# Cross-attention score units reordered by key half, with the stacked-key reload and its semaphores split per half

A Trainium2 kernel in raw Bass, reviewed for correctness before it was run.

## The reference

~~~python
import numpy as np
import jax
import jax.numpy as jnp
def _softmax(x, axis=-1):
    return jax.nn.softmax(x, axis=axis)
def _gelu(x):
    return jax.nn.gelu(x, approximate=True)
def _silu(x):
    return jax.nn.silu(x)
def _sigmoid(x):
    return jax.nn.sigmoid(x)
def _layernorm(x, axis=-1, eps=1e-05):
    m = jnp.mean(x, axis=axis, keepdims=True)
    v = jnp.var(x, axis=axis, keepdims=True)
    return (x - m) / jnp.sqrt(v + eps)
def _scatter_add(tgt, idx, src, axis=0):
    return tgt.at[idx].add(src)
def _segment_sum(src, seg, n):
    return jax.ops.segment_sum(src, seg, n)
kernel_name = 'mk_perceiver_d1_seqx_r4_88277a'
def setup_inputs(seed: int=0):
    np.random.seed(seed)
    _w = jnp.asarray
    def _rec_inputs():
        import jax
        import jax.numpy as jnp
        _rk = jax.random.key(seed)
        x = 7.22e-05 + 1 * jax.random.normal(jax.random.fold_in(_rk, 1), (1, 128, 256), jnp.float32)
        _lenS = 128 - jax.random.randint(jax.random.fold_in(_rk, 7), (1,), 0, max(1, 128 // 4) + 1, jnp.int32)
        _lenS2 = 12544 - jax.random.randint(jax.random.fold_in(_rk, 8), (1,), 0, max(1, 12544 // 4) + 1, jnp.int32)
        _ctx_1024P = jax.random.normal(jax.random.fold_in(_rk, 11), (1, 16, 256), jnp.float32)
        _ctx_1024c = jax.random.dirichlet(jax.random.fold_in(_rk, 511), 0.3 * jnp.ones((16,), jnp.float32), (1, 12544))
        _ctx_1024t = jnp.einsum('bsk,bkd->bsd', _ctx_1024c, _ctx_1024P)
        _ctx_1024t = _ctx_1024t * jax.lax.rsqrt(jnp.mean(jnp.square(_ctx_1024t)) + 1e-12) * 0.953939
        ctx_1024 = 4.13588e-05 + 0.999923 * (_ctx_1024t + 0.3 * jax.random.normal(jax.random.fold_in(_rk, 611), (1, 12544, 256), jnp.float32))
        _validS = jnp.arange(128)[None, :] < _lenS[:, None]
        _validS2 = jnp.arange(12544)[None, :] < _lenS2[:, None]
        _causal = jnp.tril(jnp.ones((128, 128), dtype=bool))
        mask_BxSxS2_bf0 = jnp.logical_not(jnp.ones((1, 128, 12544), dtype=bool))
        return (x, ctx_1024, mask_BxSxS2_bf0)
    x, ctx_1024, mask_BxSxS2_bf0 = _rec_inputs()
    def _L0_xattn_setup():
        import jax, jax.numpy as jnp
        import numpy as np
        N_HEAD = 16
        D_MODEL = 256
        D_HEAD = D_MODEL // N_HEAD
        NEG_FILL = -10000000.0
        key = jax.random.key(seed)
        ks = jax.random.split(key, 10)
        B, S = (4, 512)
        scale = 1.0 / np.sqrt(D_MODEL)
        inp = {'q': jax.random.normal(ks[0], (B, S, D_MODEL), jnp.float32), 'k': jax.random.normal(ks[1], (B, S, D_MODEL), jnp.float32), 'v': jax.random.normal(ks[2], (B, S, D_MODEL), jnp.float32), 'attention_mask': jnp.zeros((B, S, S), dtype=bool), 'Wq': jax.random.normal(ks[3], (D_MODEL, D_MODEL), jnp.float32) * scale, 'bq': jnp.zeros((D_MODEL,), jnp.float32), 'Wk': jax.random.normal(ks[4], (D_MODEL, D_MODEL), jnp.float32) * scale, 'bk': jnp.zeros((D_MODEL,), jnp.float32), 'Wv': jax.random.normal(ks[5], (D_MODEL, D_MODEL), jnp.float32) * scale, 'bv': jnp.zeros((D_MODEL,), jnp.float32)}
        return inp
    _L0_xattn_all = _L0_xattn_setup()
    _L0_xattn_in = {k: v for k, v in _L0_xattn_all.items() if k in ('Wq', 'bq', 'Wk', 'bk', 'Wv', 'bv')}
    del _L0_xattn_all
    def _L0_attn_setup():
        import math
        import jax, jax.numpy as jnp
        import numpy as np
        B, S, D, H = (2, 512, 256, 16)
        HD = D // H
        key = jax.random.key(seed)
        k1, k2, k3 = jax.random.split(key, 3)
        h = jax.random.normal(k1, (B, S, D), dtype=jnp.float32)
        Wqvk = jax.random.normal(k2, (D, 3 * D), dtype=jnp.float32) * (1.0 / math.sqrt(D))
        Wo = jax.random.normal(k3, (D, D), dtype=jnp.float32) * (1.0 / math.sqrt(D))
        return {'h': h, 'Wqvk': Wqvk, 'Wo': Wo}
    _L0_attn_all = _L0_attn_setup()
    _L0_attn_in = {k: v for k, v in _L0_attn_all.items() if k in ('Wqvk', 'Wo')}
    del _L0_attn_all
    def _L0_ffn_setup():
        import jax, jax.numpy as jnp
        import numpy as np
        BLOCK = 32
        W_BITS = 4
        ACT_BITS = 16
        def act_qdq(x):
            qmax = 2.0 ** (ACT_BITS - 1) - 1.0
            scale = jnp.maximum(jnp.max(jnp.abs(x)) / qmax, 1e-12)
            return jnp.clip(jnp.round(x / scale), -qmax - 1.0, qmax) * scale
        def fixed_qdq_u16(x):
            scale = 1.0 / 65536.0
            return jnp.clip(jnp.round(x / scale), 0.0, 65535.0) * scale
        def lpbq_dequant(w):
            O, I = w.shape
            qmax = 2.0 ** (W_BITS - 1) - 1.0
            wb = w.reshape(O, I // BLOCK, BLOCK)
            s = jnp.maximum(jnp.max(jnp.abs(wb), axis=-1, keepdims=True) / qmax, 1e-12)
            wq = jnp.clip(jnp.round(wb / s), -qmax - 1.0, qmax) * s
            return wq.reshape(O, I)
        key = jax.random.key(seed)
        k1, k2, k3, k4 = jax.random.split(key, 4)
        B, S, H, I = (2, 1024, 256, 768)
        x = jax.random.normal(k1, (B, S, H), jnp.float32)
        w_gate = jax.random.normal(k2, (I, H), jnp.float32) * 0.02
        w_up = jax.random.normal(k3, (I, H), jnp.float32) * 0.02
        w_down = jax.random.normal(k4, (H, I), jnp.float32) * 0.02
        return {'x': x, 'w_gate': w_gate, 'w_up': w_up, 'w_down': w_down}
    _L0_ffn_all = _L0_ffn_setup()
    _L0_ffn_in = {k: v for k, v in _L0_ffn_all.items() if k in ('w_gate', 'w_up', 'w_down')}
    del _L0_ffn_all
    return {'x': x, 'ctx_1024': ctx_1024, 'mask_BxSxS2_bf0': mask_BxSxS2_bf0, 'L0_xattn_Wq': _L0_xattn_in['Wq'], 'L0_xattn_bq': _L0_xattn_in['bq'], 'L0_xattn_Wk': _L0_xattn_in['Wk'], 'L0_xattn_bk': _L0_xattn_in['bk'], 'L0_xattn_Wv': _L0_xattn_in['Wv'], 'L0_xattn_bv': _L0_xattn_in['bv'], 'L0_attn_Wqvk': _L0_attn_in['Wqvk'], 'L0_attn_Wo': _L0_attn_in['Wo'], 'L0_ffn_w_gate': _L0_ffn_in['w_gate'], 'L0_ffn_w_up': _L0_ffn_in['w_up'], 'L0_ffn_w_down': _L0_ffn_in['w_down']}
def reference(x, ctx_1024, mask_BxSxS2_bf0, L0_xattn_Wq, L0_xattn_bq, L0_xattn_Wk, L0_xattn_bk, L0_xattn_Wv, L0_xattn_bv, L0_attn_Wqvk, L0_attn_Wo, L0_ffn_w_gate, L0_ffn_w_up, L0_ffn_w_down):
    import jax
    import jax.numpy as jnp
    def _L0_xattn_ref(q, k, v, attention_mask, Wq, bq, Wk, bk, Wv, bv):
        import jax, jax.numpy as jnp
        import numpy as np
        N_HEAD = 16
        D_MODEL = 256
        D_HEAD = D_MODEL // N_HEAD
        NEG_FILL = -10000000.0
        B, Sq, _ = q.shape
        Sk = k.shape[1]
        qh = (q @ Wq.T + bq).reshape(B, Sq, N_HEAD, D_HEAD)
        kh = (k @ Wk.T + bk).reshape(B, Sk, N_HEAD, D_HEAD)
        vh = (v @ Wv.T + bv).reshape(B, Sk, N_HEAD, D_HEAD)
        scores = jnp.einsum('bqhd,bkhd->bhqk', qh, kh) / np.sqrt(D_HEAD)
        scores = jnp.where(attention_mask[:, None, :, :], NEG_FILL, scores)
        probs = jax.nn.softmax(scores, axis=-1)
        out = jnp.einsum('bhqk,bkhd->bqhd', probs, vh)
        return out.reshape(B, Sq, N_HEAD * D_HEAD)
    def _L0_attn_ref(h, Wqvk, Wo):
        import math
        import jax, jax.numpy as jnp
        import numpy as np
        B, S, D, H = (2, 512, 256, 16)
        HD = D // H
        b, s, d = h.shape
        qvk = (h @ Wqvk).reshape(b, s, 3, H, HD)
        q, v, k = (qvk[:, :, 0], qvk[:, :, 1], qvk[:, :, 2])
        scores = jnp.einsum('bshi,bthi->bsth', q, k)
        mask = jnp.where(jnp.arange(s)[None, :] > jnp.arange(s)[:, None], jnp.float32(-jnp.inf), jnp.float32(0.0))
        scores = scores + mask[None, :, :, None]
        scores = scores / math.sqrt(d)
        weights = jax.nn.softmax(scores, axis=2)
        wv = jnp.einsum('bsth,bthi->bshi', weights, v).reshape(b, s, d)
        return wv @ Wo
    def _L0_ffn_ref(x, w_gate, w_up, w_down):
        import jax, jax.numpy as jnp
        import numpy as np
        BLOCK = 32
        W_BITS = 4
        ACT_BITS = 16
        def act_qdq(x):
            qmax = 2.0 ** (ACT_BITS - 1) - 1.0
            scale = jnp.maximum(jnp.max(jnp.abs(x)) / qmax, 1e-12)
            return jnp.clip(jnp.round(x / scale), -qmax - 1.0, qmax) * scale
        def fixed_qdq_u16(x):
            scale = 1.0 / 65536.0
            return jnp.clip(jnp.round(x / scale), 0.0, 65535.0) * scale
        def lpbq_dequant(w):
            O, I = w.shape
            qmax = 2.0 ** (W_BITS - 1) - 1.0
            wb = w.reshape(O, I // BLOCK, BLOCK)
            s = jnp.maximum(jnp.max(jnp.abs(wb), axis=-1, keepdims=True) / qmax, 1e-12)
            wq = jnp.clip(jnp.round(wb / s), -qmax - 1.0, qmax) * s
            return wq.reshape(O, I)
        x = act_qdq(x)
        up = act_qdq(x @ lpbq_dequant(w_up).T)
        gate = act_qdq(x @ lpbq_dequant(w_gate).T)
        sig = fixed_qdq_u16(jax.nn.sigmoid(gate))
        gate = act_qdq(gate * sig)
        o = act_qdq(gate * up)
        return o @ lpbq_dequant(w_down).T
    x = x + _L0_xattn_ref(_layernorm(x, axis=-1), ctx_1024, ctx_1024, mask_BxSxS2_bf0, L0_xattn_Wq, L0_xattn_bq, L0_xattn_Wk, L0_xattn_bk, L0_xattn_Wv, L0_xattn_bv)
    x = x + _L0_attn_ref(_layernorm(x, axis=-1), L0_attn_Wqvk, L0_attn_Wo)
    x = x + _L0_ffn_ref(_layernorm(x, axis=-1), L0_ffn_w_gate, L0_ffn_w_up, L0_ffn_w_down)
    return x
_drawn_inputs = setup_inputs
def setup_inputs(seed=0):
    import zlib
    import numpy as np
    out = dict(_drawn_inputs(seed))
    spreads = {'L0_xattn_bq': (0.0, 0.338), 'L0_xattn_bk': (0.0, 0.8), 'L0_xattn_bv': (0.0, 0.1)}
    factors = {}
    for name, (base, spread) in spreads.items():
        noise = np.random.default_rng([zlib.crc32(name.encode()), seed]).standard_normal(out[name].shape)
        drawn = base * np.exp(spread * noise) if base else spread * noise
        out[name] = jnp.asarray(drawn.astype(out[name].dtype))
    for name, factor in factors.items():
        out[name] = (out[name] * factor).astype(out[name].dtype)
    return out
~~~

## The kernel before

This version passed the check below.

Parts that the change does not touch are left out, as marked.

~~~python
import concourse.bass as bass
from concourse import mybir
from contextlib import ExitStack
H = 16
HD = 16
D = H * HD
Q = 128
SK = 12544
F = 768
P = 128
DC = D // P
KT = SK // P
T = 7
NB = KT // T
BK = T * P
HK = BK // 2
HT = H // DC
PR = H // 2
SLOTS = 3
STRIDE = SLOTS + 1
SR = 96
VW = HD + 1
TILE_ROWS = P // 4
PAIR_ROWS = P // 2
MAX_ROWS = (32, 96)
NG = H // 2
PIECES = 4
UP = (6, 8)
GROUPS = [range(g + w * UP[0], g + UP[0] + w * UP[1]) for g in range(0, T * PR, sum(UP)) for w in range(2)]
UNITS = len(GROUPS)
SLOTS_P = 4
V_TILES = [range(t, min(t + 2, T)) for t in range(0, T, 2)]
NV = len(V_TILES)
PROJECTIONS = (("k", 0, 0), None, ("v", 0), None, ("k", 0, 1), None, ("v", 1), None,
               ("k", 1, 0), None, ("v", 2), None, ("k", 1, 1), None, ("v", 3), None)
ROOT_GUESS = 1597463007.0
LEAST = -3.0e38
MAGIC = 12582912.0
TILE_PARTS = (slice(0, 1), slice(1, 3), slice(3, 6))
EPS = 1e-5
BIG = -float(2 ** 60)
BLOCK = 32
FT = F // P
FH = F // 2
LAG = NG // 2
PREPARE_SLOT = 9
WARM_FIRST = 9
WARM_OPEN = 2
WARM_FOLD = 23
WARM_PASS = 5
WARM_SELF = (0, 0, 0, 1)
WARM = (14, 10, 7, 8, 9, 13, 6, 2)
def perceiver_layer(nc: bass.Bass, x_d, ctx_d, maskn_d, maskt_d, wqn_d, wqr_d, bqn_d, bqr_d, wk_d, bk_d, wv_d, bv_d,
# ... lines 54 to 56 left out
    ALU, ACT, AX = mybir.AluOpType, mybir.ActivationFunctionType, mybir.AxisListType
    k_hi_d = nc.dram_tensor("k_hi_scratch", [NB, DC, P, BK], f32, kind="Internal").ap()
    k_lo_d = nc.dram_tensor("k_lo_scratch", [NB, DC, P, BK], f32, kind="Internal").ap()
    v_d = nc.dram_tensor("v_scratch", [NB, P, T * H * VW], f32, kind="Internal").ap()
    with ExitStack() as stack_of_contexts:
        enter = stack_of_contexts.enter_context
        def sb(name, shape, dt=f32):
            return enter(nc.sbuf_tensor(name, shape, dt))
        def sem(name):
            return enter(nc.semaphore(name))
# ... lines 67 to 72 left out
        WN = 3 * DC * F
# ... lines 74 to 77 left out
        k_lo = sb("k_lo", [P, DC, BK], f32r)
        k_stack = sb("k_stack", [P, 2, PR, BK], f32r)
        ctx_parts = k_stack[:, 1, :, :].rearrange("p (b c l) k -> p b c l k", b=2, c=2)
        ctx_hi, ctx_lo = ctx_parts[:, :, 0], ctx_parts[:, :, 1]
        middle = sb("middle", [P, 4 * 8 * Q])
        mask_all = middle[:, 0:SK // 4].bitcast(i32)
        probs = [area[:, n * UP[0] * 2 * Q:(UP[0] + n * UP[1]) * 2 * Q] for area in (middle, late) for n in range(2)]
        v_in = sb("v_in", [P, 2 * T * H * VW])
        v_ring = v_in[:, :].rearrange("p (b t h w) -> p b t h w", b=2, t=T, h=H)
        w_kv = v_in[:, 2 * PR * Q:2 * PR * Q + 2 * DC * D]
        q_pair = sb("q_pair", [P, 2, DC, Q], f32r)
        q_stack = sb("q_stack", [P, PR, 2, Q], f32r)
        down_w = sb("down_w", [P, FT * D])
        wqn = sb("wqn", [P, DC, D])
# ... lines 92 to 127 left out
        w_rec = sb("w_rec", [P, WN // BLOCK])
        ps_a = enter(nc.psum_tensor("ps_a", [P, 7, 512], f32))
        ps_k = enter(nc.psum_tensor("ps_k", [P, 512], f32))
        ps_v = ps_a[:, 6, :]
        UNIT_BANK = (0, UP[0] // 2)
        attended = ps_k[:, :]
        ps_x = ps_a[:, 4, :]
        flipped_banks = (ps_a[:, 4, :], ps_a[:, 5, :], ps_v, ps_k[:, :])
        wk_in, wv_in, w_high, eyes_set = sem("wk_in"), sem("wv_in"), sem("w_high"), sem("eyes_set")
        x_in, eye_in, wqn_in, bq_in, masks_in, rows_in = (
            sem(n) for n in ("x_in", "eye_in", "wqn_in", "bq_in", "masks_in", "rows_in"))
        bk_in, bv_in, causal_in, attn_w_in, ffn_w_in = (
            sem(n) for n in ("bk_in", "bv_in", "causal_in", "attn_w_in", "ffn_w_in"))
        mask_all_in = [sem(f"mask_all_in{i}") for i in range(2)]
        first_in = [sem(f"first_in{i}") for i in range(2)]
        ctx_in = [sem(f"ctx_in{i}") for i in range(2)]
        mask_in = [sem(f"mask_in{i}") for i in range(2)]
        mask_t_in = [sem(f"mask_t_in{i}") for i in range(2)]
        hi_stored = [[sem(f"hi_stored{i}{m}") for m in range(DC)] for i in range(2)]
        lo_stored = [sem(f"lo_stored{m}") for m in range(DC)]
        v_stored = [sem(f"v_stored{i}") for i in range(2)]
        stack_in = [sem(f"stack_in{i}") for i in range(2)]
        v_back = [sem(f"v_back{i}") for i in range(2)]
        out_stored = sem("out_stored")
        consts_set, row_mask_clear, rows_ready, x3_ready, bias_ready, eye_spread = (
            sem(n) for n in ("consts_set", "row_mask_clear", "rows_ready", "x3_ready", "bias_ready", "eye_spread"))
        ctx_hi_ready, ctx_split, w_split = sem("ctx_hi_ready"), sem("ctx_split"), sem("w_split")
        shared_scored = sem("shared_scored")
        max_copied, run_taken = sem("max_copied"), sem("run_taken")
        k_projected, v_projected, v_evacuated = (sem(n) for n in ("k_projected", "v_projected", "v_evacuated"))
        hi_ready, lo_ready = sem("hi_ready"), sem("lo_ready")
        max_scored, max_taken = sem("max_scored"), sem("max_taken")
        row_max_ready, max_rows_ready = sem("row_max_ready"), sem("max_rows_ready")
        first_rows_set, second_rows_set = sem("first_rows_set"), sem("second_rows_set")
        scored, exp_done, prob_slots_free = (sem(n) for n in ("scored", "exp_done", "prob_slots_free"))
        q_ready, q_projected, q_copied, q_spread = sem("q_ready"), sem("q_projected"), sem("q_copied"), sem("q_spread")
        normed, transposed, transposed_copied = sem("normed"), sem("transposed"), sem("transposed_copied")
        flag_asked, flag_summed, flag_ready = sem("flag_asked"), sem("flag_summed"), sem("flag_ready")
        sums_copied, sums_turned = sem("sums_copied"), sem("sums_turned")
        weights_ready = sem("weights_ready")
        q2_projected, k2_projected, v2_projected, q2_copied, k2_copied, v2_copied = (
            sem(n) for n in ("q2_projected", "k2_projected", "v2_projected", "q2_copied", "k2_copied", "v2_copied"))
        self_scored, self_max_ready, self_lowered, self_exp, self_attended, self_copied, self_turned = (
# ... lines 171 to 185 left out
        ffn_wt = w_raw[:, DC * F:].rearrange("p (w c o) -> p w c o", w=2, c=DC)
        eye_4 = down_w[:, 0:STRIDE * P]
        down_wt = down_w[:, :].rearrange("p (t o) -> p t o", t=FT)
        q2_split = late[:, 0:2 * D].rearrange("p (e m q) -> p e m q", e=2, m=DC)
# ... lines 190 to 193 left out
        sig = late[:, 2 * F:3 * F]
        qr = v_in[:, 0:PR * Q].rearrange("p (a q) -> p a q", a=PR)
        qh = v_in[:, PR * Q:2 * PR * Q].rearrange("p (a q) -> p a q", a=PR)
        hidden = late[:, 3 * F:4 * F]
        gate_size = middle[:, 0:F]
# ... lines 199 to 202 left out
        def group_heads(u):
            m, e, n = u // 4, u // 2 % 2, u % 2
            rows = ((2, 3), (0, 1)) if n == 0 else ((0, 1), (2, 3))
            return [[(j, m * HT + 2 * j + e) for j in part] for part in rows]
        def copied_rows(u):
            return running[:, 2 * (u ^ 1):2 * (u ^ 1) + 2, :]
        def pair_scores(u, w):
            bank = w * (2 + 2 * (u % 2))
            return ps_a[:, bank:bank + 2, 0:HK]
        def cell(u, k, ab):
            if UP[u % 2] == 8:
                return 2 * ab + k // 4, k % 4
            if ab == 0:
                return (1, k) if k < 2 else (0, k - 2)
            return (2, k) if k < 4 else (1, k - 2)
        def max_rows(ab, part):
            row, a = MAX_ROWS[ab], part * PR // 2
            return (q_stack[row:row + 1, a:a + PR // 2, ab, :],
                    ps_a[row:row + 1, 3 + 2 * part:5 + 2 * part, :].rearrange("p n (a b q) -> p (n a) b q", a=2, b=2)[:, :, ab, :])
        def scored_in(slot):
            u = slot // 2
            return (1, u + LAG) if u < LAG else (0, u - LAG)
        block = enter(nc.Block())
        @block.sync
        def _(sp):
# ... lines 228 to 243 left out
            sp.wait_ge(row_mask_clear, 1)
            for slot in range(1, STRIDE):
                sp.dma_start(row_mask[slot::STRIDE, 0:2], pairmask_d[0:2 * HD, :]).then_inc(rows_in, 16)
            sp.dma_start(row_mask[SLOTS::STRIDE, 2:4], pairmask_d[0:2 * HD, :]).then_inc(rows_in, 16)
            sp.dma_start(ctx_bufs[1], ctx_d[1]).then_inc(ctx_in[1], 16)
            sp.dma_start(bv[:], bv_d).then_inc(bv_in, 16)
            sp.dma_start(wqvk[:], wqvk_d).then_inc(attn_w_in, 16)
            sp.dma_start(wo[:], wo_d).then_inc(attn_w_in, 16)
            def load(s, par):
                sp.wait_ge(ctx_split, (s - 1) * PIECES)
                sp.dma_start(ctx_bufs[par], ctx_d[s]).then_inc(ctx_in[par], 16)
            def store_keys(s, par, m):
                sp.wait_ge(hi_ready, (s * DC + m + 1) * 2)
                sp.dma_start(k_hi_d[s, m], k_hi[:, par, m, :].bitcast(f32)).then_inc(hi_stored[par][m], 16)
                sp.wait_ge(lo_ready, (s * DC + m + 1) * 2)
                sp.dma_start(k_lo_d[s, m], k_lo[:, m, :].bitcast(f32)).then_inc(lo_stored[m], 16)
            def store_values(s, par):
                sp.wait_ge(v_evacuated, s * NV + NV)
                sp.dma_start(v_d[s], v_new[:, par].rearrange("p t h w -> p (t h w)")).then_inc(v_stored[par], 16)
            with sp.Fori(1, NB // 2) as i:
                for par in range(2):
                    s = i * 2 - 2 + par
                    load(s + 2, par)
                    store_keys(s, par, 0)
                    store_keys(s, par, 1)
                    store_values(s, par)
            def load_keys(b, par):
                for m in range(DC):
                    for slot in range(1, STRIDE):
                        src = (k_lo_d if slot == 2 else k_hi_d)[b, m]
                        sp.dma_start(k_stack[slot::STRIDE, par, m * PR // 2:(m + 1) * PR // 2, :].bitcast(f32),
                                     src.rearrange("(p r) k -> r p k", r=2 * HD)).then_inc(stack_in[par], 16)
            def load_values(b, par):
                sp.dma_start(v_in[:, par * T * H * VW:(par + 1) * T * H * VW], v_d[b]).then_inc(v_back[par], 16)
            def wait_keys_stored(b):
                for m in range(DC):
                    sp.wait_ge(hi_stored[b][m], 16)
                    sp.wait_ge(lo_stored[m], 16 * (b + 1))
            wait_keys_stored(0)
            load_keys(0, 0)
            for par in range(2):
                for m in range(DC):
                    store_keys(NB - 2 + par, par, m)
                store_values(NB - 2 + par, par)
            sp.wait_ge(w_split, 2)
            sp.wait_ge(q_spread, 8)
            sp.wait_ge(v_stored[0], 16)
            load_values(0, 0)
            wait_keys_stored(1)
            sp.wait_ge(consts_set, 9)
            load_keys(1, 1)
            sp.wait_ge(v_stored[1], 16)
            load_values(1, 1)
            for m in range(DC):
                for par in range(2):
                    sp.wait_ge(hi_stored[par][m], 16 * NB // 2)
                sp.wait_ge(lo_stored[m], 16 * NB)
            for par in range(2):
                sp.wait_ge(v_stored[par], 16 * NB // 2)
            sp.wait_ge(lo_ready, NB * DC * 2)
            sp.wait_ge(row_max_ready, NB + 1)
            sp.dma_start(w_raw[:, 0:DC * F], wup_d).then_inc(ffn_w_in, 16)
            sp.dma_start(w_raw[:, DC * F:2 * DC * F], wgate_d).then_inc(ffn_w_in, 16)
            sp.dma_start(w_raw[:, 2 * DC * F:], wdown_d).then_inc(ffn_w_in, 16)
            with sp.Fori(1, NB // 2) as i:
                for par in range(2):
                    b = i * 2 + par
                    sp.wait_ge(scored, (b - 1) * UNITS)
                    load_keys(b, par)
                    sp.wait_ge(prob_slots_free, (b - 1) * UNITS + SLOTS_P)
                    load_values(b, par)
            sp.wait_ge(out_stored, 16)
        @block.gpsimd
        def _(pool):
            fills = ((zeros_b[:], 0.0),
                     (v_new.rearrange("p b t h w -> p (b t h) w")[:, :, HD:VW], 1.0),
                     (ones_c[:], 1.0), (magic[:, 0:1], MAGIC), (magic[:, 1:2], -MAGIC), (magic[:, 2:3], EPS),
                     (k_stack[:, 0, 0:PR // 2, :].bitcast(f32), 1.0),
                     (k_stack[:, 0, PR // 2:, :].bitcast(f32), 1.0))
            for n, (fill, value) in enumerate(fills[:-2]):
                nc.gpsimd.memset(fill, value).then_inc(consts_set, 1)
                pool.wait_ge(consts_set, n + 1)
            def split_context(s, par, first):
                for n in range(PIECES):
                    pool.wait_ge(ctx_hi_ready, s * PIECES + n + 1)
                    if not first:
                        pool.wait_ge(run_taken, (s - 2) * NG + LAG + 2 * n)
                    c, half = n // 2, slice(n % 2 * HK, (n % 2 + 1) * HK)
                    nc.gpsimd.tensor_tensor(ctx_lo[:, par, c, half], ctx_bufs[par][:, c * BK:(c + 1) * BK][:, half],
                                            ctx_hi[:, par, c, half].bitcast(f32), ALU.subtract).then_inc(ctx_split, 1)
            def load_rows(s, par, first):
# ... lines 335 to 337 left out
                pool.dma_start(mask_b[:, par, :], maskn_d[s].bitcast(u8)).then_inc(mask_in[par], 16)
            def spread_queries(ab):
                nc.gpsimd.tensor_scalar(q_stack[:, :, ab, :], qr, row_mask[:, ab:ab + 1], 1.0, ALU.mult,
                                        ALU.mult).then_inc(q_spread, 1)
                nc.gpsimd.tensor_scalar(qh, qr, row_mask[:, 2 + ab:3 + ab], 1.0, ALU.mult, ALU.mult).then_inc(q_spread, 1)
                pool.wait_ge(q_spread, 4 * ab + 1)
                nc.gpsimd.tensor_scalar(q_stack[:, :, ab, :], q_stack[:, :, ab, :].bitcast(f32), row_mask[:, 4:5], 1.0,
                                        ALU.mult, ALU.mult).then_inc(q_spread, 1)
                pool.wait_ge(q_spread, 4 * ab + 3)
                nc.gpsimd.tensor_tensor(q_stack[:, :, ab, :], q_stack[:, :, ab, :].bitcast(f32), qh,
                                        ALU.add).then_inc(q_spread, 1)
                pool.wait_ge(q_spread, 4 * ab + 4)
            pool.wait_ge(mask_all_in[1], 16)
            load_rows(0, 0, True)
# ... lines 352 to 357 left out
            spread_queries(1)
            split_context(2, 0, False)
            load_rows(2, 0, False)
            for n, (fill, value) in enumerate(fills[-2:]):
                nc.gpsimd.memset(fill, value).then_inc(consts_set, 1)
                pool.wait_ge(consts_set, len(fills) - 1 + n)
            split_context(3, 1, False)
            load_rows(3, 1, False)
            with pool.Fori(2, NB // 2) as i:
                split_context(i * 2, 0, False)
                load_rows(i * 2, 0, False)
                split_context(i * 2 + 1, 1, False)
                load_rows(i * 2 + 1, 1, False)
            pool.wait_ge(v_projected, NB * NV)
            pool.wait_ge(ctx_split, NB * PIECES)
            nc.gpsimd.memset(k_stack[:, 1, :, :].bitcast(f32), 1.0).then_inc(consts_set, 1)
            pool.wait_ge(max_scored, NB * NG)
            for b in range(2):
                pool.wait_ge(mask_in[b], NB * 8)
                pool.dma_start(mask_b[:, b, :], maskt_d[b].bitcast(u8)).then_inc(mask_t_in[b], 16)
            with pool.Fori(1, NB // 2) as i:
                for par in range(2):
                    b = i * 2 + par
                    pool.wait_ge(mask_t_in[par], i * 16)
                    pool.wait_ge(scored, (b - 1) * UNITS)
                    pool.dma_start(mask_b[:, par, :], maskt_d[b].bitcast(u8)).then_inc(mask_t_in[par], 16)
        @block.scalar
        def _(act):
# ... lines 386 to 398 left out
            act.wait_ge(eye_in, 16)
            nc.scalar.copy(eye_4.rearrange("p (n s) -> p n s", s=STRIDE),
                           eye[:, :].unsqueeze(2).to_broadcast([P, P, STRIDE])).then_inc(eye_spread, 1)
            root(1)
            nc.scalar.activation(stats[:, 21:22], magic[:, 1:2], ACT.Exp)
# ... lines 404 to 422 left out
            def copy_scores(s, u):
# ... lines 424 to 426 left out
                else:
                    act.wait_ge(run_taken, s * NG + u - 1)
                    nc.scalar.copy(staged[:, u % 2], pair_scores(u, 0)).then_inc(max_copied, 1)
            def evacuate(s, par, first=False, ahead=2):
                if not (isinstance(s, int) and s < 2):
                    act.wait_ge(max_scored, (s - 1) * NG)
                    act.wait_ge(v_stored[par], (s - par) * 8)
                for slot, work in enumerate(PROJECTIONS):
# ... lines 435 to 452 left out
                    else:
                        evacuate_keys(s, par, work[1], work[2], isinstance(s, int) and s < 2)
                        if first and slot == 0:
                            act.wait_ge(bq_in, 16)
                            nc.scalar.mul(bqs[:], bqn[:], HD ** -0.5).then_inc(bias_ready, 1)
                            act.wait_ge(bias_ready, 1)
                            act.wait_ge(q_projected, 1)
                            for m in range(DC):
                                nc.scalar.activation(x3[:, m * Q:(m + 1) * Q], ps_a[:, 1, m * Q:(m + 1) * Q], ACT.Identity,
                                                     bias=bqs[:, m:m + 1], scale=HD ** -0.5).then_inc(x3_ready, 1)
                    of_last, u = scored_in(slot)
                    if not (of_last and first):
# ... lines 465 to 482 left out
            for part in range(2):
                act.wait_ge(max_rows_ready, 2 * part + 2)
                nc.scalar.mul(*max_rows(0, part), 1.0).then_inc(first_rows_set, 1)
            for par in range(2):
                act.wait_ge(v_stored[par], 16 * NB // 2)
            with act.Fori(0, NB // 2) as i:
                for u in range(2 * UNITS):
                    n = i * 2 * UNITS + u
                    act.wait_ge(scored, n + 1)
                    act.wait_ge(prob_slots_free, n + 1)
                    width = len(GROUPS[u % UNITS]) * 2 * Q
# ... lines 494 to 501 left out
            act.wait_ge(v2_projected, 1)
            nc.scalar.copy(v2_sb[:, :, 0:HD], ps_a[:, 5, 0:D].rearrange("p (h d) -> p h d", h=H)).then_inc(v2_copied, 1)
            for j in range(4):
                act.wait_ge(self_lowered, j + 1)
# ... lines 506 to 536 left out
        def _(dve):
            steps = [0]
            def link(instruction):
                steps[0] += 1
                instruction.then_inc(dve_steps, 1)
                dve.wait_ge(dve_steps, steps[0])
            def layernorm_by_root(nth, src):
                link(nc.vector.bn_stats(stats[:, 0:6], src))
                nc.vector.bn_aggr(stats[:, 8:10], stats[:, 0:6]).then_inc(variance_ready, 1)
# ... lines 546 to 597 left out
            ask_flag(1)
            dve.wait_ge(rows_in, 16 * STRIDE)
            link(nc.vector.tensor_tensor(row_mask[:, 4:6], row_mask[:, 0:4:2], row_mask[:, 1:4:2], ALU.add))
            link(nc.vector.tensor_scalar(row_mask[:, 5:6], row_mask[:, 5:6], -2.0, None, ALU.mult))
# ... lines 602 to 645 left out
            for part in range(2):
                dve.wait_ge(max_rows_ready, 2 * part + 2)
                nc.vector.tensor_scalar(*max_rows(1, part), 1.0, None, ALU.mult).then_inc(second_rows_set, 1)
            dve.wait_ge(ffn_w_in, 48)
            scale_b = w_scale[:, :].unsqueeze(2).to_broadcast([P, WN // BLOCK, BLOCK])
# ... lines 651 to 662 left out
            link(nc.vector.tensor_tensor(x1[:], x0[:], bv[:], ALU.add))
            dve.wait_ge(prob_slots_free, NB * UNITS + SLOTS_P)
            for half in range(2):
                nc.vector.tensor_copy(sums_sb[:, half * D:(half + 1) * D], attended[:, half * D:(half + 1) * D]
# ... lines 667 to 705 left out
            def scales(nth, count, at):
# ... lines 707 to 710 left out
                return nc.vector.reciprocal(small[:, at + 1:at + 2], small[:, at:at + 1])
            def shift_up(dst, src, at):
                return nc.vector.tensor_scalar(dst, src, small[:, at + 1:at + 2], MAGIC, ALU.mult, ALU.add)
            def limit(dst):
# ... lines 715 to 769 left out
        def _(pe):
            part_pairs = ((w_hi, ctx_hi), (w_hi, ctx_lo), (w_lo, ctx_hi))
            terms = [(w, part, c) for w, part in part_pairs for c in range(DC)]
            def project_keys(s, par, m, n):
# ... lines 774 to 776 left out
                for k, (w, part, c) in enumerate(terms):
                    if very_first:
                        pe.wait_ge((ctx_hi_ready, ctx_split, w_split)[k // DC], c + 1 if k < 2 * DC else 1)
                    last = nc.tensor.matmul(ps_k[:, 0:HK], w[:, 0, c, m * P:(m + 1) * P],
                                            part[:, par, c, n * HK:(n + 1) * HK], start=(k == 0), stop=(k == len(terms) - 1))
                last.then_inc(k_projected, 1)
            def project_values(s, par, k):
# ... lines 784 to 789 left out
                last.then_inc(v_projected, 1)
            def project(s, par, slot):
                work = PROJECTIONS[slot]
                if work is None:
# ... lines 794 to 796 left out
                else:
                    project_values(s, par, work[1])
            def score_for_max(s, par, u, masked):
                m, n = u // 4, u % 2
                if u % LAG == 0:
# ... lines 802 to 807 left out
                if opening and s * NG + u > 0:
                    pe.wait_ge(run_taken, s * NG + u)
                if not opening:
                    pe.wait_ge(max_copied, (s - 1) * NG + u)
                if not (opening and s * NG + u < 2):
                    pe.wait_ge(max_taken, s * NG + u - 1)
                keys = slice(n * HK, (n + 1) * HK)
                outs = []
                for w, part in enumerate(group_heads(u)):
                    for at, (j, head) in enumerate(part):
                        rows = slice(j * TILE_ROWS, (j + 1) * TILE_ROWS)
                        outs.append(pair_scores(u, w)[:, at, :])
                        last = nc.tensor.matmul(outs[-1], q_pair[rows, head % 2, m, :], k_hi[rows, par, m, keys],
                                                start=True, stop=not masked, skip_group_check=True)
                if masked:
                    for out in outs:
                        last = nc.tensor.matmul(out, big_eye[:], mask_b[:, par, keys], start=False, stop=True,
                                                skip_group_check=True)
                last.then_inc(max_scored, 1)
# ... lines 827 to 852 left out
            pe.wait_ge(eye_spread, 1)
            for a in range(PR):
                last = nc.tensor.matmul(ps_a[:, 4 + a // 4, (a % 4) * Q:(a % 4 + 1) * Q],
                                        eye_4[:, (a % 4) * P:(a % 4 + 1) * P],
# ... lines 857 to 865 left out
            def attend(masked):
                pe.wait_ge(q_ready, 1)
                pe.wait_ge(eyes_set, 2)
                def slots(s, par, which):
                    for slot in which:
                        project(s, par, slot)
                        of_last, u = scored_in(slot)
                        score_for_max(s - of_last, (1 - par) if of_last else par, u, masked)
                def step(s, par):
                    pe.wait_ge(ctx_split, (s + 1) * PIECES)
                    slots(s, par, range(0, H, 2))
                score_for_max(0, 0, 0, masked)
                slots(0, 0, range(H - 2 * LAG + 2, H, 2))
                step(1, 1)
                with pe.Fori(1, NB // 2) as i:
                    step(i * 2, 0)
                    step(i * 2 + 1, 1)
                for u in range(LAG, NG):
                    score_for_max(NB - 1, 1, u, masked)
                pe.wait_ge(lo_ready, NB * DC * 2)
                keep_clock(attended, WARM_FOLD)
                pe.wait_ge(row_max_ready, NB + 1)
                pe.wait_ge(v_evacuated, NB * NV)
                columns = [head for u in range(NG) for _, head in group_heads(u)[1]]
                for h in range(H):
                    last = nc.tensor.matmul(ps_a[MAX_ROWS[h % 2]:MAX_ROWS[h % 2] + 1, 3 + h // 4, (h % 4) * Q:(h % 4 + 1) * Q], neg_max[:, columns.index(h):columns.index(h) + 1], eye_b[:],
                                            start=True, stop=True)
                    if h % 4 == 3:
                        last.then_inc(max_rows_ready, 1)
                nc.tensor.matmul(attended, zeros_b[:, 0:P], zeros_b[:], start=True, stop=True,
                                 skip_group_check=True).then_inc(prob_slots_free, SLOTS_P)
                pe.wait_ge(q_spread, 8)
                pe.wait_ge(consts_set, 8)
                def score(b_par, u, shared, opening=False):
                    base = UNIT_BANK[u % 2]
                    if masked:
                        places = [(cell(u, k, ab), g // PR) for k, g in enumerate(GROUPS[u]) for ab in range(2)]
                        for (bank, at), t in places:
                            nc.tensor.matmul(ps_a[:, base + bank, at * Q:(at + 1) * Q], big_eye[:],
                                             mask_b[:, b_par, t * P:(t + 1) * P], start=(at == 0), stop=False,
                                             skip_group_check=True)
                    for k, g in enumerate(GROUPS[u]):
                        t, a = divmod(g, PR)
                        if opening and t == 0 and a % (PR // 2) == 0:
                            pe.wait_ge(first_rows_set, a // (PR // 2) + 1)
                            pe.wait_ge(second_rows_set, a // (PR // 2) + 1)
                        for ab in range(2):
                            bank, at = cell(u, k, ab)
                            if UP[u % 2] == 6 and (k, ab) == (4, 1):
                                pe.wait_ge(shared_scored, shared)
                            half = slice(ab * PAIR_ROWS, (ab + 1) * PAIR_ROWS)
                            last = nc.tensor.matmul(ps_a[:, base + bank, at * Q:(at + 1) * Q],
                                                    k_stack[half, b_par, a, t * P:(t + 1) * P], q_stack[half, a, ab, :],
                                                    start=not masked, stop=True, skip_group_check=True)
                            if UP[u % 2] == 6 and (k, ab) == (1, 0):
                                last.then_inc(shared_scored, 1)
                    last.then_inc(scored, 1)
                def add_up(b_par, u, slot):
                    for k in range(2 * len(GROUPS[u])):
                        t, h = divmod(2 * GROUPS[u][0] + k, H)
                        j, c = h % 4, h // 4
                        bank, at = cell(u, k // 2, k % 2)
                        col = bank * 4 + at
                        last = nc.tensor.matmul(attended[32 * j:32 * j + VW, c * Q:(c + 1) * Q], v_ring[:, b_par, t, h, :],
                                                probs[slot][:, col * Q:(col + 1) * Q], start=False, stop=False,
                                                skip_group_check=True)
                    last.then_inc(prob_slots_free, 1)
                def arrive(b, par):
                    pe.wait_ge(stack_in[par], (b - par) * 48 + 96)
                    if masked:
                        pe.wait_ge(mask_t_in[par], (b - par) * 8 + 16)
                def two_blocks(i, final):
                    for u in range(0, 2 * UNITS, 2):
                        ending = final and u == 2 * UNITS - 2
                        for w in (u, u + 1):
                            if not ending:
                                pe.wait_ge(exp_done, i * (2 * UNITS) + w + 1)
                                nxt = (w + 2) % (2 * UNITS)
                                if nxt == 0:
                                    arrive(i * 2 + 2, 0)
                                if nxt == UNITS:
                                    pe.wait_ge(consts_set, 9)
                                    arrive(i * 2 + 1, 1)
                                score(nxt // UNITS, nxt % UNITS, i * UNITS + w // 2 + 2)
                        if u % UNITS == 0:
                            pe.wait_ge(v_back[u // UNITS], i * 16 + 16)
                        for w in (u, u + 1):
                            if ending:
                                pe.wait_ge(exp_done, i * (2 * UNITS) + w + 1)
                            add_up(w // UNITS, w % UNITS, w % SLOTS_P)
                arrive(0, 0)
                score(0, 0, 1, True)
                score(0, 1, 1, True)
                for _ in range(WARM_PASS):
                    nc.tensor.matmul(attended, zeros_b[:, 0:P], zeros_b[:], start=False, stop=False, skip_group_check=True)
                with pe.Fori(0, NB // 2 - 1) as i:
                    two_blocks(i, False)
                two_blocks(NB // 2 - 1, True)
            def finish():
                for c in range(4):
                    pe.wait_ge(sums_copied, c // 2 + 1)
                    last = nc.tensor.transpose(ps_x[:, c * P:(c + 1) * P], sums_sb[:, c * P:(c + 1) * P], eye[:])
                last.then_inc(sums_turned, 1)
                def turn_rows(nth):
                    pe.wait_ge(normed, nth)
                    for c in range(DC):
                        last = nc.tensor.transpose(ps_k[:, c * Q:(c + 1) * Q], xn[:, c * P:(c + 1) * P], eye[:])
                    last.then_inc(transposed, 1)
                for j in range(4):
                    nc.tensor.matmul(ps_a[:, j, :], big_eye[:], causal_b[:, :].unsqueeze(1).to_broadcast([P, 4, Q]),
                                     start=True, stop=False, skip_group_check=True)
                keep_clock(ps_v, WARM[0])
                turn_rows(2)
                pe.wait_ge(transposed_copied, 2)
# ... lines 980 to 993 left out
                def self_scores(banks, flipped):
                    for m in range(DC):
                        for e in range(2):
                            for j in range(4):
                                rows = slice(j * TILE_ROWS, (j + 1) * TILE_ROWS)
                                q, keys = q2_split[rows, e, m, :], k2_t[rows, m, :]
                                n = 2 * m + e
                                last = nc.tensor.matmul(banks[j][:, n * Q:(n + 1) * Q], keys if flipped else q, q if flipped else keys,
                                                        start=False, stop=not flipped, skip_group_check=True)
                    return last
                def causal_terms(js):
                    for j in js:
                        nc.tensor.matmul(flipped_banks[j], causal_b[:], big_eye[:].unsqueeze(1).to_broadcast([P, 4, Q]),
                                         start=True, stop=False, skip_group_check=True)
                pe.wait_ge(q2_copied, 1)
                causal_terms((0, 3))
                pe.wait_ge(k2_copied, 1)
                self_scores([ps_a[:, j, :] for j in range(4)], False).then_inc(self_scored, 1)
                pe.wait_ge(v2_copied, 1)
                causal_terms((1, 2))
                self_scores(flipped_banks, True)
                def lower(j):
                    pe.wait_ge(self_max_ready, j + 1)
                    for n in range(4):
                        at = 4 * j + n
                        last = nc.tensor.matmul(flipped_banks[j][:, n * Q:(n + 1) * Q], self_max[:, at:at + 1].to_broadcast([P, P]),
                                                eye_b[:], start=False, stop=True, skip_group_check=True)
                    last.then_inc(self_lowered, 1)
                def attend_self(j):
# ... lines 1023 to 1087 left out
def kernel(x, ctx_1024, mask_BxSxS2_bf0, L0_xattn_Wq, L0_xattn_bq, L0_xattn_Wk, L0_xattn_bk, L0_xattn_Wv, L0_xattn_bv,
# ... lines 1089 to 1128 left out
    for name, a in arrays.items():
        a = np.ascontiguousarray(a)
        inputs[f"in_{name}"] = a
        args.append(nc.dram_tensor(f"in_{name}", a.shape, mybir.dt.from_np(a.dtype), kind="ExternalInput").ap())
    out = nc.dram_tensor("out", (Q, D), mybir.dt.float32, kind="ExternalOutput").ap()
# ... lines 1134 to 1137 left out
~~~

## The change

The second pass now walks each key block by head half: units 0 to 3 cover pairs 0 to 3 over all seven key tiles, and units 4 to 7 cover pairs 4 to 7. Each half of `k_stack` gets its own arrival semaphore. The sync engine can therefore refill a half as soon as its four units are scored, instead of waiting for the whole block. The opening units wait only for the first half of the keys and of the maximum rows, and the second half is awaited where unit `HU` is about to be scored.

~~~diff
--- before.py
+++ after.py
@@ -25,10 +25,12 @@
 MAX_ROWS = (32, 96)
 NG = H // 2
 PIECES = 4
 UP = (6, 8)
-GROUPS = [range(g + w * UP[0], g + UP[0] + w * UP[1]) for g in range(0, T * PR, sum(UP)) for w in range(2)]
+ORDER = [(t, a) for m in range(DC) for t in range(T) for a in range(m * PR // DC, (m + 1) * PR // DC)]
+GROUPS = [ORDER[g + w * UP[0]:g + UP[0] + w * UP[1]] for g in range(0, T * PR, sum(UP)) for w in range(2)]
 UNITS = len(GROUPS)
+HU = UNITS // DC
 SLOTS_P = 4
 V_TILES = [range(t, min(t + 2, T)) for t in range(0, T, 2)]
 NV = len(V_TILES)
 PROJECTIONS = (("k", 0, 0), None, ("v", 0), None, ("k", 0, 1), None, ("v", 1), None,
@@ -145,9 +147,9 @@
         mask_t_in = [sem(f"mask_t_in{i}") for i in range(2)]
         hi_stored = [[sem(f"hi_stored{i}{m}") for m in range(DC)] for i in range(2)]
         lo_stored = [sem(f"lo_stored{m}") for m in range(DC)]
         v_stored = [sem(f"v_stored{i}") for i in range(2)]
-        stack_in = [sem(f"stack_in{i}") for i in range(2)]
+        stack_in = [[sem(f"stack_in{i}{m}") for m in range(DC)] for i in range(2)]
         v_back = [sem(f"v_back{i}") for i in range(2)]
         out_stored = sem("out_stored")
         consts_set, row_mask_clear, rows_ready, x3_ready, bias_ready, eye_spread = (
             sem(n) for n in ("consts_set", "row_mask_clear", "rows_ready", "x3_ready", "bias_ready", "eye_spread"))
@@ -266,22 +268,22 @@
                     load(s + 2, par)
                     store_keys(s, par, 0)
                     store_keys(s, par, 1)
                     store_values(s, par)
-            def load_keys(b, par):
-                for m in range(DC):
-                    for slot in range(1, STRIDE):
-                        src = (k_lo_d if slot == 2 else k_hi_d)[b, m]
-                        sp.dma_start(k_stack[slot::STRIDE, par, m * PR // 2:(m + 1) * PR // 2, :].bitcast(f32),
-                                     src.rearrange("(p r) k -> r p k", r=2 * HD)).then_inc(stack_in[par], 16)
+            def load_keys(b, par, m):
+                for slot in range(1, STRIDE):
+                    src = (k_lo_d if slot == 2 else k_hi_d)[b, m]
+                    sp.dma_start(k_stack[slot::STRIDE, par, m * PR // 2:(m + 1) * PR // 2, :].bitcast(f32),
+                                 src.rearrange("(p r) k -> r p k", r=2 * HD)).then_inc(stack_in[par][m], 16)
             def load_values(b, par):
                 sp.dma_start(v_in[:, par * T * H * VW:(par + 1) * T * H * VW], v_d[b]).then_inc(v_back[par], 16)
             def wait_keys_stored(b):
                 for m in range(DC):
                     sp.wait_ge(hi_stored[b][m], 16)
                     sp.wait_ge(lo_stored[m], 16 * (b + 1))
             wait_keys_stored(0)
-            load_keys(0, 0)
+            for m in range(DC):
+                load_keys(0, 0, m)
             for par in range(2):
                 for m in range(DC):
                     store_keys(NB - 2 + par, par, m)
                 store_values(NB - 2 + par, par)
@@ -290,9 +292,10 @@
             sp.wait_ge(v_stored[0], 16)
             load_values(0, 0)
             wait_keys_stored(1)
             sp.wait_ge(consts_set, 9)
-            load_keys(1, 1)
+            for m in range(DC):
+                load_keys(1, 1, m)
             sp.wait_ge(v_stored[1], 16)
             load_values(1, 1)
             for m in range(DC):
                 for par in range(2):
@@ -307,10 +310,11 @@
             sp.dma_start(w_raw[:, 2 * DC * F:], wdown_d).then_inc(ffn_w_in, 16)
             with sp.Fori(1, NB // 2) as i:
                 for par in range(2):
                     b = i * 2 + par
-                    sp.wait_ge(scored, (b - 1) * UNITS)
-                    load_keys(b, par)
+                    for m in range(DC):
+                        sp.wait_ge(scored, (b - 2) * UNITS + (m + 1) * HU)
+                        load_keys(b, par, m)
                     sp.wait_ge(prob_slots_free, (b - 1) * UNITS + SLOTS_P)
                     load_values(b, par)
             sp.wait_ge(out_stored, 16)
         @block.gpsimd
@@ -895,21 +899,17 @@
                 nc.tensor.matmul(attended, zeros_b[:, 0:P], zeros_b[:], start=True, stop=True,
                                  skip_group_check=True).then_inc(prob_slots_free, SLOTS_P)
                 pe.wait_ge(q_spread, 8)
                 pe.wait_ge(consts_set, 8)
-                def score(b_par, u, shared, opening=False):
+                def score(b_par, u, shared):
                     base = UNIT_BANK[u % 2]
                     if masked:
-                        places = [(cell(u, k, ab), g // PR) for k, g in enumerate(GROUPS[u]) for ab in range(2)]
+                        places = [(cell(u, k, ab), t) for k, (t, _) in enumerate(GROUPS[u]) for ab in range(2)]
                         for (bank, at), t in places:
                             nc.tensor.matmul(ps_a[:, base + bank, at * Q:(at + 1) * Q], big_eye[:],
                                              mask_b[:, b_par, t * P:(t + 1) * P], start=(at == 0), stop=False,
                                              skip_group_check=True)
-                    for k, g in enumerate(GROUPS[u]):
-                        t, a = divmod(g, PR)
-                        if opening and t == 0 and a % (PR // 2) == 0:
-                            pe.wait_ge(first_rows_set, a // (PR // 2) + 1)
-                            pe.wait_ge(second_rows_set, a // (PR // 2) + 1)
+                    for k, (t, a) in enumerate(GROUPS[u]):
                         for ab in range(2):
                             bank, at = cell(u, k, ab)
                             if UP[u % 2] == 6 and (k, ab) == (4, 1):
                                 pe.wait_ge(shared_scored, shared)
@@ -921,19 +921,20 @@
                                 last.then_inc(shared_scored, 1)
                     last.then_inc(scored, 1)
                 def add_up(b_par, u, slot):
                     for k in range(2 * len(GROUPS[u])):
-                        t, h = divmod(2 * GROUPS[u][0] + k, H)
+                        t, a = GROUPS[u][k // 2]
+                        h = 2 * a + k % 2
                         j, c = h % 4, h // 4
                         bank, at = cell(u, k // 2, k % 2)
                         col = bank * 4 + at
                         last = nc.tensor.matmul(attended[32 * j:32 * j + VW, c * Q:(c + 1) * Q], v_ring[:, b_par, t, h, :],
                                                 probs[slot][:, col * Q:(col + 1) * Q], start=False, stop=False,
                                                 skip_group_check=True)
                     last.then_inc(prob_slots_free, 1)
-                def arrive(b, par):
-                    pe.wait_ge(stack_in[par], (b - par) * 48 + 96)
-                    if masked:
+                def arrive(b, par, m):
+                    pe.wait_ge(stack_in[par][m], (b - par) * 24 + 48)
+                    if masked and m == 0:
                         pe.wait_ge(mask_t_in[par], (b - par) * 8 + 16)
                 def two_blocks(i, final):
                     for u in range(0, 2 * UNITS, 2):
                         ending = final and u == 2 * UNITS - 2
@@ -941,22 +942,30 @@
                             if not ending:
                                 pe.wait_ge(exp_done, i * (2 * UNITS) + w + 1)
                                 nxt = (w + 2) % (2 * UNITS)
                                 if nxt == 0:
-                                    arrive(i * 2 + 2, 0)
+                                    arrive(i * 2 + 2, 0, 0)
+                                if nxt == HU:
+                                    pe.wait_ge(first_rows_set, 2)
+                                    pe.wait_ge(second_rows_set, 2)
+                                    arrive(i * 2, 0, 1)
                                 if nxt == UNITS:
                                     pe.wait_ge(consts_set, 9)
-                                    arrive(i * 2 + 1, 1)
+                                    arrive(i * 2 + 1, 1, 0)
+                                if nxt == UNITS + HU:
+                                    arrive(i * 2 + 1, 1, 1)
                                 score(nxt // UNITS, nxt % UNITS, i * UNITS + w // 2 + 2)
                         if u % UNITS == 0:
                             pe.wait_ge(v_back[u // UNITS], i * 16 + 16)
                         for w in (u, u + 1):
                             if ending:
                                 pe.wait_ge(exp_done, i * (2 * UNITS) + w + 1)
                             add_up(w // UNITS, w % UNITS, w % SLOTS_P)
-                arrive(0, 0)
-                score(0, 0, 1, True)
-                score(0, 1, 1, True)
+                arrive(0, 0, 0)
+                pe.wait_ge(first_rows_set, 1)
+                pe.wait_ge(second_rows_set, 1)
+                score(0, 0, 1)
+                score(0, 1, 1)
                 for _ in range(WARM_PASS):
                     nc.tensor.matmul(attended, zeros_b[:, 0:P], zeros_b[:], start=False, stop=False, skip_group_check=True)
                 with pe.Fori(0, NB // 2 - 1) as i:
                     two_blocks(i, False)
~~~

## The check

The check is the build for the chip, then a run in the instruction-level simulator with its race detector on. The run must end, and the outputs must be finite and agree with the reference within bounds. The ways it can end:

A. it passes
B. a data race: two accesses to the same memory (SBUF, PSUM or DRAM) that nothing orders, a PSUM bank conflict among them
C. a semaphore race: a wait that different increments can meet, or an increment or clear that is not ordered with a wait and can change what the wait sees
D. deadlock or hang: instructions wait on each other for ever, whether the build finds the cycle, the simulator stops, or the run times out
E. NaN or inf turns up in an output or on the way
F. wrong values: finite, but they differ from the reference by more than the check allows
G. a read of memory that was never written or still holds another tile's data, or an access out of bounds
H. the build refuses the kernel: no space, an operand or instruction that the hardware rules do not allow, or a check of the builder such as low-precision accumulation
I. the chip stops the program with an error

## The review, before the run

**Unit order.** `ORDER` has 28 entries per half. The slices of 6, 8, 6, 8 end exactly at 28, so units 0–3 use `a` in 0..3, units 4–7 use `a` in 4..7, and `HU` is 4. Group lengths are unchanged, so `cell`, `width` and the `shared_scored` counts still hold. `add_up` takes `h = 2 * a + k % 2`, which matches the `ab` used in `score`. Safe.

**Key refill.** `load_keys(b, par, m)` overwrites block b-2's half m. It waits for `scored` at `(b - 2) * UNITS + (m + 1) * HU`. For b=2 that is 4 and then 8, which are exactly the last readers of each half. Safe.

**Arrival counts.** Three DMAs of 16 give 48 per load and half. `(b - par) * 24 + 48` gives 48 for b=0 and 96 for b=2. The next load on the same semaphore is gated by scores issued after the PE wait, so increments of two blocks cannot mix. Safe.

**Wait placement.** `nxt` values 4, 8, 12 and 0 wait for (block 2i, half 1), (2i+1, 0), (2i+1, 1) and (2i+2, 0). The final trip skips the last prefetch. The mask wait at `m == 0` covers the whole block, and the pool refills the mask only after all eight units. Safe.

**Deadlock.** Block 2's half 0 needs `scored` 4, which the PE reaches using block 0 alone. The values of block 2 need `add_up` of block 0, which needs only the initial loads. No cycle.

**Opening and the maximum rows.** This place deserves the least trust. The PE writes the negated maxima to `ps_a[MAX_ROWS[h % 2]..., 3 + h // 4, ...]`, which is banks 3 to 6. ScalarE and VectorE then evacuate them through `max_rows(ab, part)`, which reads `ps_a[row:row + 1, 3 + 2 * part:5 + 2 * part, :]`. Part 0 is banks 3 and 4; part 1 is banks 5 and 6. The `*_rows_set` semaphores therefore say two things: the `q_stack` rows are written, and the PSUM source has been read.

In the old code unit 0 was `range(0, 6)`. It reached a=4 at t=0 and waited for both semaphores at 2. Unit 1 followed, so both parts had left PSUM before it wrote.

The new opening waits only for `pe.wait_ge(first_rows_set, 1)` and `pe.wait_ge(second_rows_set, 1)`, then issues `score(0, 0, 1)` and `score(0, 1, 1)`. Unit 0 writes banks 0–2, which is harmless. Unit 1 has base `UNIT_BANK[1]` = 3, and `cell` returns `2 * ab + k // 4`, so it writes banks 3, 4, 5 and 6 on all 128 partitions. Its second matmul, k=0 with ab=1, already lands in bank 5.

Nothing orders that write after ScalarE's part-1 read of row 32 or VectorE's part-1 read of row 96 in banks 5 and 6. The waits for value 2 come at `nxt == HU`, after units 1, 2 and 3 have been issued. `arrive(0, 0, 0)` is only a DMA wait, `shared_scored` is raised by the PE itself, and `q_spread` and `consts_set` do not depend on these reads. `max_rows_ready` orders the maxima before the reads, not the reads before the next write.

The deferred wait is enough for the `q_stack` rows of pairs 4–7 but not for the PSUM banks. The Trainium skill's PSUM page says that a PE write against a read by another engine in one bank and quadrant is a collision that the hardware does not arbitrate. If the write won, the rows for heads 8–15 would hold scores instead of maxima, so wrong values are the second possibility. The race detector should report the unordered pair first.

**Numerics.** Only the order in which the heads' matmuls into `attended` follow one another changes; within each head `t` still runs from 0 to 6.

Chances: A 5%, B 87%, C 2%, D 2%, E 1%, F 2%, G 0.5%, H 0.5%, I 0%.

Forecast: B

## The result

The version failed with a data race.

~~~text
PsumBankConflict: PSUM bank conflict (core 0): PE WRITE(ps_a) and the earlier Activation READ(ps_a) both use PSUM bank 5, partitions 32-63, and nothing orders them: the earlier instruction is Activation instruction #295 and engine PE is only synchronized with Activation instructions through #294. Two engines may not access one 2048-byte PSUM bank within the same 32-partition quadrant at the same time, reads included and whether or not their bytes overlap (here partitions 32-32 on Activation and 0-127 on PE): the bank is one single-ported RAM per partition and the hardware does not arbitrate. On trn2 the NEFF runs to completion and NRT reports TRAINIUM_NC_ERROR_TYPE_PSUM_COLLISION (NRT_EXEC_COMPLETED_WITH_ERR, code 1004), a colliding read can return corrupted data and a colliding Activation or DVE write is mostly dropped; measured for every pairing of a PE write, an Activation read or write and a DVE read or write in one block, clean across quadrants and across banks. Order the two with a semaphore wait, or put them on different banks. (neuron-cc's scheduler fences such pairs, in a pass concourse does not run; Tile serializes the accesses to each PSUM bank.)
Prior Instruction I-980 : ACT Activation wait:S[max_rows_ready]>=4 out=[dt.float32r@q_stack_set+66560:[[2048, 1], [256, 4], [1, 128]]] in=[dt.float32@ps_a_set+117248:[[3584, 1], [256, 4], [1, 128]], 0, 1, 0] func=ActivationFunctionType.Identity  update:S[first_rows_set]++1
Current Instruction I-2367 :  PE Matmult out=[dt.float32@ps_a_set+2560:[[3584, 128], [1, 128]]] in=[dt.float32r@q_stack_set+131712:[[2048, 64], [1, 128]], dt.float32r@k_stack_set+919424:[[14336, 64], [1, 128]]] start_tensor_calc=True stop_tensor_calc=True tile_size=(64, 128) tile_position=(64, 0) 
~~~

## The repair

A later version passed the same check. Against the failing version:

~~~diff
--- before.py
+++ after.py
@@ -939,38 +939,36 @@
                     for u in range(0, 2 * UNITS, 2):
                         ending = final and u == 2 * UNITS - 2
                         for w in (u, u + 1):
                             if not ending:
                                 pe.wait_ge(exp_done, i * (2 * UNITS) + w + 1)
                                 nxt = (w + 2) % (2 * UNITS)
                                 if nxt == 0:
                                     arrive(i * 2 + 2, 0, 0)
                                 if nxt == HU:
-                                    pe.wait_ge(first_rows_set, 2)
-                                    pe.wait_ge(second_rows_set, 2)
                                     arrive(i * 2, 0, 1)
                                 if nxt == UNITS:
                                     pe.wait_ge(consts_set, 9)
                                     arrive(i * 2 + 1, 1, 0)
                                 if nxt == UNITS + HU:
                                     arrive(i * 2 + 1, 1, 1)
                                 score(nxt // UNITS, nxt % UNITS, i * UNITS + w // 2 + 2)
                         if u % UNITS == 0:
                             pe.wait_ge(v_back[u // UNITS], i * 16 + 16)
                         for w in (u, u + 1):
                             if ending:
                                 pe.wait_ge(exp_done, i * (2 * UNITS) + w + 1)
                             add_up(w // UNITS, w % UNITS, w % SLOTS_P)
                 arrive(0, 0, 0)
-                pe.wait_ge(first_rows_set, 1)
-                pe.wait_ge(second_rows_set, 1)
-                score(0, 0, 1)
-                score(0, 1, 1)
+                for u in range(2):
+                    pe.wait_ge(first_rows_set, u + 1)
+                    pe.wait_ge(second_rows_set, u + 1)
+                    score(0, u, 1)
                 for _ in range(WARM_PASS):
                     nc.tensor.matmul(attended, zeros_b[:, 0:P], zeros_b[:], start=False, stop=False, skip_group_check=True)
                 with pe.Fori(0, NB // 2 - 1) as i:
                     two_blocks(i, False)
                 two_blocks(NB // 2 - 1, True)
             def finish():
                 for c in range(4):
                     pe.wait_ge(sums_copied, c // 2 + 1)
                     last = nc.tensor.transpose(ps_x[:, c * P:(c + 1) * P], sums_sb[:, c * P:(c + 1) * P], eye[:])
~~~

## Which parts matter

Each of these was run through the same check:

- only the part of the repair at lines 948 to 949 (from `pe.wait_ge(first_rows_set, 2)`) of the failing version: failed with a data race, as before
- only the part of the repair at lines 964 to 967 (from `pe.wait_ge(first_rows_set, 1)`) of the failing version: passed the check

## Why

**The fault.** The opening of the second pass waits only for the first half of the maximum rows, then scores two units:

`pe.wait_ge(first_rows_set, 1)`
`pe.wait_ge(second_rows_set, 1)`
`score(0, 0, 1)`
`score(0, 1, 1)`

The two semaphores carry two facts: the rows of `q_stack` are written, and the PSUM source of that copy has been read. `max_rows(ab, part)` reads `ps_a[row:row + 1, 3 + 2 * part:5 + 2 * part, :]`, so part 0 occupies banks 3 and 4, and part 1 occupies banks 5 and 6.

Unit 1 has base `UNIT_BANK[1]`, which is 3. With eight entries `cell` returns `2 * ab + k // 4, k % 4`, so its writes cover banks 3 to 6. Its operands all have `a` in 0..3, so it does not need the `q_stack` rows of part 1. It does need banks 5 and 6 to be empty.

**The message, decoded.** A `ps_a` row is 3584 elements.
- The PE output offset 2560 is 5 × 512, which is bank 5, column 0.
- The key offset is 919424 = 64 × 14336 + 2 × 896 + 128, which gives `a` = 2, `t` = 1. The query offset is 131712 = 64 × 2048 + 2 × 256 + 128, which gives `a` = 2, `ab` = 1.
- `ORDER` gives unit 0 the entries (0,0) to (1,1), so unit 1 starts at (1,2). The instruction is the second matmul of `score(0, 1, 1)`: k = 0, `ab` = 1. The in-loop copies of this unit come only after the waits for 2, so the opening call is meant.
- The ScalarE input offset is 117248 = 32 × 3584 + 2560, which is row 32, bank 5. Its output 66560 = 32 × 2048 + 4 × 256 is `a` = 4. This is `max_rows(0, 1)`.

"Only synchronized … through #294" fits a wait satisfied by the part-0 copy; the part-1 copy is #295. The waits for 2 stand at `nxt == HU`, after units 1, 2 and 3.

Before the change, unit 0 was `range(0, 6)`. It met `a` = 4 at t = 0 and waited there for both semaphores at 2, before unit 1. That wait protected the banks as well as the rows.

**The repair.** The loop over `u` waits for `u + 1` on both semaphores before `score(0, u, 1)`. Unit 0, in banks 0 to 2, still starts after part 0. Unit 1 starts only after both engines have read part 1. This is a real cure, since the completed read now precedes the write. The run of lines 964 to 967 alone passed.

Removing the two waits at `nxt == HU` has nothing to do with the cure. That part alone failed with a data race, as before. Once the opening waits for 2, those waits are already satisfied, so the removal is tidying.

**Not settled.** VectorE's `max_rows(1, 1)` reads row 96 in the same banks and was equally unordered by the code, but the message names only the ScalarE read. A version that fixes only `first_rows_set` was not run. Whether the accesses would overlap in time is not shown.

## On a chip

Yes, if the two accesses overlap in time: the Trainium skill's PSUM page says a TensorE write against a ScalarE read in one bank and quadrant is not arbitrated, ends with status 1004 and mostly gives the reader wrong data. If the matmuls of unit 1 finished first, ScalarE would copy scores into the maximum rows of `q_stack` for heads 8, 10, 12 and 14, and VectorE likewise for heads 9, 11, 13 and 15, which follows from the code. How often the timing would allow either is not shown.

## The review in hindsight

The review was right, in letter, place and instruction. The deciding step was to read `first_rows_set` and `second_rows_set` as also meaning "the PSUM source has been read", and then to compare the banks of `max_rows` with the banks that `cell` and `UNIT_BANK[1]` give to unit 1. From there it predicted that the "second matmul, k=0 with ab=1, already lands in bank 5", and the offsets in the message decode to that matmul.

Working out what the old order had guaranteed also mattered: unit 0 met `a` = 4 and waited for 2 before unit 1 began. It then ruled out the other waits in the opening one by one, rather than taking the deferred wait at `nxt == HU` as sufficient. The tool reported the ScalarE pair; the VectorE pair that the review also named was not reported separately.

## What to carry to other kernels

When a reordering lets a wait move later, list everything that wait ordered, not only the data its name mentions. A semaphore raised by a copy out of PSUM also says that this copy has finished reading its banks; where the next write shares a bank and 32-partition quadrant with another engine's read, that read has to be ordered before the write as well, for example by a direct wait or through a wait that this copy's engine made before the copy. Check each unit that now runs before the wait against the banks still being read, by bank and 32-partition quadrant, even where its inputs do not need the copied values.
